# A change to a kernel

A Trainium2 kernel in raw Bass. Each change is traced through the code before it is run; then its result is given, and at the end why.

## The inputs

The reference program's inputs, by name, type and shape:

~~~text
L0_attn_x: float32 [4, 1024, 256]
L0_attn_W_in: float32 [256, 560]
L0_attn_b_in: float32 [560]
L0_attn_A_log: float32 [16]
L0_attn_W_out: float32 [256, 256]
L0_attn_b_out: float32 [256]
L0_ffn_Wg_s: float32 [512, 256]
L0_ffn_Wu_s: float32 [512, 256]
L0_ffn_Wd_s: float32 [256, 512]
L0_ffn_Wg: float32 [8, 512, 256]
L0_ffn_Wu: float32 [8, 512, 256]
L0_ffn_Wd: float32 [8, 256, 512]
L0_ffn_Wr: float32 [8, 256]
L0_ffn_rb: float32 [8]
L1_attn_Wqkv: float32 [256, 768]
L1_attn_bqkv: float32 [768]
L1_attn_Wout: float32 [256, 256]
L1_attn_bout: float32 [256]
L1_ffn_w_router: float32 [256, 8]
L1_ffn_wi: float32 [8, 256, 1024]
L1_ffn_wo: float32 [8, 1024, 256]
~~~

## The kernel

This version passes the check below. Parts that the changes do not touch are left out, as marked.

~~~python
import concourse.bass as bass
from concourse import mybir
from concourse.alu_op_type import AluOpType as ALU
from contextlib import ExitStack
F32 = mybir.dt.float32
BF16 = mybir.dt.bfloat16
F22 = mybir.dt.float32r
I32 = mybir.dt.int32
ACT = mybir.ActivationFunctionType
AX = mybir.AxisListType
P = 128
BATCH, SEQ, D = 4, 1024, 256
# ... lines 13 to 16 left out
E = 8
# ... lines 18 to 23 left out
HEADS, HD = 16, 16
# ... lines 25 to 27 left out
        self.engine, self.sem, self.n = engine, sem, 0
# ... lines 29 to 35 left out
    def sb(self, name, shape, dt=F32):
        return self.stack.enter_context(self.nc.sbuf_tensor(name, shape, dt))
# ... lines 38 to 67 left out
def pipelined(engine, count, produce, consume, ahead=1, unroll=2, first=0):
# ... lines 69 to 81 left out
def by_twos(engine, count, step, first=0):
# ... lines 83 to 87 left out
def reusable(i):
    return i + 1
# ... lines 90 to 96 left out
def norm_route_and_scan(nc, signals, x_src, X, st, xnT, xn_dram, wr_src, bias, const, route, tables, w, weights, experts):
    L, G, TG = 0, 1, NT
    NC = 2 * NT
    NCE = E * NC
# ... lines 101 to 122 left out
    with phase(nc, signals) as stack:
# ... lines 124 to 131 left out
        CT = NT // CHUNKS
# ... lines 133 to 136 left out
        T = m.sb(f"totals0", [P, NCE])
# ... lines 138 to 140 left out
        after = m.sb(f"block_after0", [P, BLOCKS0, E])
# ... lines 142 to 173 left out
        z_done, z_ready, o_done, o_read = m.sem("z_done"), m.sem("z_ready"), m.sem("gelu_o_done"), m.sem("gelu_o_read")
# ... lines 175 to 180 left out
        exp_wanted, exp_ready = m.sem(f"exp_wanted0"), m.sem(f"exp_ready0")
# ... lines 182 to 184 left out
        ps = stack.enter_context(nc.psum_tensor(f"ps_route0", [P, 8, 512], F32))
# ... lines 186 to 193 left out
        def _(sp):
            def load_x(c):
                part = slice(c * CT, (c + 1) * CT)
# ... lines 197 to 314 left out
        def _(act):
# ... lines 316 to 323 left out
            def copy(i):
                s = i % 2
                act.wait_ge(xt_done, made(i))
                act.wait_ge(lg_done, reusable(i))
                nc.scalar.copy(xt[s][:], ps_xt[s]).then_inc(xt_ready, 1)
                nc.scalar.copy(xnT[:, :, bass.ts(i, P)], ps_xt[s]).then_inc(xt_kept, 1)
# ... lines 330 to 363 left out
        def _(dve):
# ... lines 365 to 413 left out
            for i in range(NT):
                c, at = i // CT + 1, i % CT
# ... lines 416 to 434 left out
            gate = route["gate"][:].rearrange("p (k t) -> p k t", k=2)
# ... lines 436 to 493 left out
                V.tensor_scalar(placed[s][:, :, 0, :], hot_block[s][:], const["part_no"], None, ALU.mult)
# ... lines 495 to 518 left out
def shared_expert(nc, signals, X, xnT, w, route, y_dram, stats):
    N = 512
    IC = I0 // P
    GROUPS = TOK // N
    with phase(nc, signals) as stack:
# ... lines 524 to 542 left out
        ps = stack.enter_context(nc.psum_tensor("ps_shared", [P, 8, 512], F32))
# ... lines 544 to 626 left out
        def _(dve):
# ... lines 628 to 636 left out
            def gate(g, i):
# ... lines 638 to 661 left out
                        last = V.scalar_tensor_tensor(X[:, tile, :], back[:, s, k, t, :], route["gate"][:, bass.ds(tile + k * NT, 1)],
                                                      X[:, tile, :], ALU.mult, ALU.add)
# ... lines 664 to 678 left out
def routed_experts(nc, signals, X, w, route, xn_dram, y_dram, const):
    IC = I0 // P
    with phase(nc, signals) as stack:
# ... lines 682 to 695 left out
        ps = stack.enter_context(nc.psum_tensor("ps_routed", [P, 8, 512], F32))
# ... lines 697 to 712 left out
        def _(pool):
            def gather(i, s, turn):
                pool.wait_ge(xt_done, reusable(i))
                nc.gpsimd.tensor_copy(ids[s][:], route["token"][:, bass.ds(i, 1)]).then_inc(ids_ready, 1)
# ... lines 717 to 728 left out
        def _(pe):
# ... lines 730 to 733 left out
            def turn_rows(i, s, turn):
                pe.wait_ge(gathered[s], turn * 16 + 16)
# ... lines 736 to 739 left out
            def turn_hidden(i, s, turn):
                pe.wait_ge(h_ready, made(i))
                pe.wait_ge(ht_ready, reusable(i))
# ... lines 743 to 745 left out
            def up(i, s, turn):
                e = pe.value_load(route["expert"][0:1, bass.ds(i, 1)], min_val=0, max_val=E - 1)
                pe.wait_ge(h_ready, reusable(i))
                pe.wait_ge(xt_ready, made(i))
                for bank, wt, sem in ((s, wg, g_done), (2 + s, wu, u_done)):
# ... lines 751 to 778 left out
        def _(act):
# ... lines 780 to 782 left out
            def copy_rows(i, s):
                act.wait_ge(xt_done, made(i))
                act.wait_ge(u_done, reusable(i))
                nc.scalar.copy(xt[s][:], ps_xt).then_inc(xt_ready, 1)
            def silu(i, s):
                act.wait_ge(g_done, i + 1)
                act.wait_ge(h_ready, reusable(i))
                nc.scalar.activation(sg[s][:], ps[:, s, :], ACT.Silu).then_inc(silu_ready, 1)
            def copy_result(i, s, turn):
                act.wait_ge(y_done, made(i))
                act.wait_ge(y_stored[s], storable(turn))
                nc.scalar.copy(yr[s][:], ps_y).then_inc(y_ready, 1)
# ... lines 795 to 806 left out
        def _(dve):
            dve.sem_inc(h_ready, 2)
            dve.sem_inc(ht_ready, 2)
            def gated(i, s, turn):
                dve.wait_ge(silu_ready, made(i))
                dve.wait_ge(u_done, made(i))
                dve.wait_ge(ht_done, reusable(i))
                nc.vector.tensor_tensor(h[s][:], sg[s][:], ps[:, 2 + s, :], ALU.mult).then_inc(h_ready, 1)
            def turned(i, s, turn):
                dve.wait_ge(ht_done, made(i))
                dve.wait_ge(y_done, reusable(i))
# ... lines 818 to 829 left out
def norm_route_and_qk(nc, signals, X, st, xnT, xn_dram, wr_src, const, route, v_out, w, q_dram, k_dram, bias_dram, start):
    L, G, TG = 1, G1, NT // G1
    NC = 2 * NT
    NCE = E * NC
    NB = BLOCKS1
    N = 512
    RT = 2 * HC
# ... lines 837 to 839 left out
    with phase(nc, signals) as stack:
# ... lines 841 to 858 left out
        T = m.sb("totals1", [P, NCE])
# ... lines 860 to 879 left out
        part = [m.sb(f"qk_part{s}", [P, 2, RT, N], F22) for s in range(2)]
# ... lines 881 to 884 left out
        qk_done, high_ready, low_ready = m.sem("qk_done"), m.sem("qk_high_ready"), m.sem("qk_low_ready")
# ... lines 886 to 893 left out
        exp_wanted, exp_ready = m.sem("exp_wanted1"), m.sem("exp_ready1")
# ... lines 895 to 897 left out
        ps = stack.enter_context(nc.psum_tensor("ps_route1", [P, 8, 512], F32))
# ... lines 899 to 904 left out
        def _(sp):
# ... lines 906 to 916 left out
            def store(i, s, turn):
                sp.wait_ge(xn_ready, i + 1)
                sp.dma_start(xn_dram[bass.ts(i, P), :], xn[s][:]).then_inc(xn_stored[s], 16)
# ... lines 920 to 927 left out
            def store_qk(g, s, turn):
                for part_no, ready, count in ((0, high_ready, g * RT + RT), (1, low_ready, g * RT + RT + BANKS)):
                    sp.wait_ge(ready, count)
                    for dram, tile in ((q_dram, 0), (k_dram, HC)):
                        dst = dram[part_no, bass.ds(turn * HEADS, HEADS), :, s * N:(s + 1) * N].rearrange("(c h) d t -> (h d) c t", c=HC)
                        sp.dma_start(dst, part[s][:, part_no, tile:tile + HC, :].bitcast(F32)).then_inc(qk_stored[s], 16)
# ... lines 934 to 946 left out
        def _(pe):
# ... lines 948 to 950 left out
            def transpose(i, n, turn):
                s = n % 2
                pe.wait_ge(xn_ready, i + 1)
                pe.wait_ge(xt_kept, reusable(i))
# ... lines 955 to 957 left out
            def logits(i, n, turn):
                s = n % 2
                pe.wait_ge(xt_ready, made(i))
                pe.wait_ge(lg_read, reusable(i))
# ... lines 962 to 997 left out
        def _(act):
            act.sem_inc(xt_ready, 2)
            act.sem_inc(xt_kept, 2)
            def copy(i, s, turn):
                act.wait_ge(xt_done, made(i))
                act.wait_ge(lg_done, reusable(i))
                nc.scalar.copy(xt[s][:], ps_xt[s]).then_inc(xt_ready, 1)
                nc.scalar.copy(xnT[:, :, bass.ts(i, P)], ps_xt[s]).then_inc(xt_kept, 1)
# ... lines 1006 to 1009 left out
            nc.scalar.activation(A2[:], A1[:], ACT.Exp).then_inc(exp_ready, 1)
            act.wait_ge(bias_loaded, 16)
            nc.scalar.copy(bias_cut[:], bias_rows[:]).then_inc(bias_ready, 1)
            act.wait_ge(scaled, 2)
            for n in range(GROUPS * RT):
# ... lines 1015 to 1018 left out
                nc.scalar.activation(part[g % 2][:, 0, r, :], ps[:, n % BANKS, :], ACT.Identity, bias=bqk[:, r:r + 1]).then_inc(high_ready, 1)
        @block.vector
        def _(dve):
# ... lines 1022 to 1040 left out
            def normalise(i, n, turn):
                if not isinstance(i, int) or i >= XN:
                    dve.wait_ge(xt_done, i - XN + 3)
                dve.wait_ge(xn_stored[n], storable(turn))
                V.tensor_scalar(xn[n][:], X[:, i, :], mean[:, bass.ds(i, 1)], rstd[:, bass.ds(i, 1)],
                                ALU.subtract, ALU.mult).then_inc(xn_ready, 1)
# ... lines 1047 to 1064 left out
            def low(n):
                g, r = n // RT, n % RT
                dve.wait_ge(high_ready, n + 1)
                V.scalar_tensor_tensor(part[g % 2][:, 1, r, :], ps[:, n % BANKS, :], bqk[:, r:r + 1], part[g % 2][:, 0, r, :],
                                       ALU.add, ALU.subtract).then_inc(low_ready, 1)
            full = [P, NT, E]
            step(V.reduce_max(pick[:], LG[:], AX.X))
            V.tensor_tensor(A1[:], LG[:], spread(pick[:], 2, full), ALU.subtract).then_inc(exp_wanted, 1)
            dve.wait_ge(exp_ready, 1)
# ... lines 1074 to 1077 left out
            gate = route["gate"][:].rearrange("p (g k t) -> p g k t", g=G, k=2)
# ... lines 1079 to 1117 left out
            step(V.tensor_tensor(route["gate"][:], route["gate"][:], keep[:], ALU.mult))
# ... lines 1119 to 1128 left out
            def one_hots(i):
                s, cols = i % 2, slice(i * W, (i + 1) * W)
# ... lines 1131 to 1134 left out
                V.tensor_scalar(placed[s][:, :, 0, :], hot_block[s][:], const["part_no"], None, ALU.mult)
# ... lines 1136 to 1142 left out
            step(V.tensor_copy(T[:, 0:2 * NB], ps_table))
            step(V.scalar_tensor_tensor(route["token"][:, 0:NB], table[:, 1, :], float(P), table[:, 0, :], ALU.mult, ALU.add))
            dve.sem_inc(token_ready, 1)
PART_ROWS = 3 * HD
BIAS_ROWS, MAX_ROWS = 4, 2
FIRST_ROWS = PART_ROWS + BIAS_ROWS
STACK = FIRST_ROWS + MAX_ROWS
ROW_TILE = P // 2
K_ROWS = 2 * (BIAS_ROWS + MAX_ROWS)
SLOPES = HEADS // 2
UNIT = (1.0, 0.7071067690849304)
QT = SEQ // P
PAIRS = BATCH * HEADS // 2
# ... lines 1156 to 1162 stand in the diff
FIRST_TABLES = 16 * 3
def slope_of(p):
    return p % SLOPES
def head_rows(h, first=0, count=STACK):
    return slice(h * ROW_TILE + first, h * ROW_TILE + first + count)
def attention_start(nc, signals, m, q_dram, k_dram, bias_dram, w):
    q = m.sb("q_stack0", [P, SEQ])
    k = m.sb("k_stack0", [P, 2, SEQ])
    tri_k = m.sb("tri_by_key0", [P, 2, P], BF16)
    tri_q = m.sb("tri_by_query", [P, 2, P], BF16)
    stack_loaded, tables_loaded = signals.sem("first_stack_loaded"), signals.sem("first_attn_tables_loaded")
    def rows(sp, q, loaded):
        for h in range(2):
            sp.dma_start(q[head_rows(h, PART_ROWS, BIAS_ROWS), :], bias_dram[SLOPES * K_ROWS:, :]).then_inc(loaded, 16)
    def load(sp, p, q, k, tri_k, loaded):
        both_sides = lambda ap: ap.rearrange("o d t -> (o d) t").unsqueeze(1).to_broadcast([HD, 2, SEQ])
        for h in range(2):
            bh = bass.ds(p * 2 + h, 1)
            sp.dma_start(q[head_rows(h, 0, 2 * HD), :], q_dram[0, bh].to_broadcast([2, HD, SEQ])).then_inc(loaded, 16)
            sp.dma_start(q[head_rows(h, 2 * HD, HD), :], q_dram[1, bh].rearrange("o d t -> (o d) t")).then_inc(loaded, 16)
            for n, part_no in enumerate((0, 1, 0)):
                sp.dma_start(k[head_rows(h, n * HD, HD), :, :], both_sides(k_dram[part_no, bh])).then_inc(loaded, 16)
            sp.dma_start(k[head_rows(h, PART_ROWS, BIAS_ROWS + MAX_ROWS), :, :],
                         bias_dram[bass.ds(slope_of(p) * K_ROWS, K_ROWS), :].rearrange("(r a) t -> r a t", a=2)).then_inc(loaded, 16)
        sp.dma_start(tri_k[:].rearrange("p a q -> p (a q)"),
                     w["tri_by_key"][bass.ds(slope_of(p), 1)].rearrange("o p q -> (o p) q")).then_inc(loaded, 16)
    def ahead(sp):
        sp.dma_start(tri_q[:].rearrange("p a q -> p (a q)"), w["tri_by_query"]).then_inc(tables_loaded, 16)
        rows(sp, q, tables_loaded)
        load(sp, 0, q, k, tri_k, stack_loaded)
    return {"q": q, "k": k, "tri_k": tri_k, "tri_q": tri_q, "stack_loaded": stack_loaded, "tables_loaded": tables_loaded,
            "rows": rows, "load": load, "ahead": ahead}
def attention(nc, signals, X, v, q_dram, k_dram, bias_dram, o_dram, s_dram, r_dram, route, y_dram, w, const, start, spare, w_out, out):
# ... lines 1196 to 1198 left out
    BESIDE = QT - 1
    LATE_HEADS = (HEADS - 2, 2)
    UNITS = 2 * QT
    SCORES = 4 * QT
    with phase(nc, signals) as stack:
        m = stack.memory
        qs = [start["q"]] + [m.sb(f"q_stack{s}", [P, SEQ]) for s in range(1, RING)]
        ks = [start["k"]] + [m.sb(f"k_stack{s}", [P, 2, SEQ]) for s in range(1, RING)]
# ... lines 1207 to 1213 stand in the diff
        osb = [m.sb(f"o_stage{s}", [P, 512]) for s in range(2)]
        tri_q = start["tri_q"]
        tables_loaded, first_tables = m.sem("attn_tables_loaded"), start["tables_loaded"]
        stack_loaded, max_loaded = [start["stack_loaded"]] + m.sems("stack_loaded", RING - 1), m.sems("max_loaded", 2)
        ones_ready, v_ready = m.sem("ones_ready"), m.sem("v_staged")
        s1_done, s1_read = m.sem("s1_done"), m.sem("s1_read")
        topmost_ready, high_ready, neg_ready, turned = (
            m.sem("topmost_ready"), m.sem("top_high_ready"), m.sem("neg_ready"), m.sem("neg_turned"))
        s2_done, exp_ready, pv_done = m.sem("s2_done"), m.sem("exp_ready"), m.sem("pv_done")
        o_read, o_stored = m.sem("o_read"), m.sems("o_stored", 2)
        ids = [[m.sb(f"moe_from{k}_{s}", [P, 1], I32) for s in range(2)] for k in range(2)]
        rows = [[m.sb(f"moe_rows{k}_{s}", [P, D]) for s in range(2)] for k in range(2)]
        part = m.sb("moe_part", [P, D])
# ... lines 1227 to 1229 left out
        late = [(m.sb(f"late_sums{n}", [heads * QT, P]), m.sb(f"late_inverse{n}", [heads * QT, P])) for n, heads in enumerate(LATE_HEADS)]
# ... lines 1231 to 1233 left out
        o_rows = [ks[b][:] for b in range(EARLY)]
# ... lines 1235 to 1242 left out
        ps = stack.enter_context(nc.psum_tensor("ps_attn", [P, 8, 512], F32))
        block = stack.block.enter_context(nc.Block())
        MAX_LOADS = 16 * 8
        STORES = 16 * 8
        TABLES = 16 * 2 * (RING - 1)
        def over_pairs(engine, body):
            with engine.Fori(0, PAIRS // RING - 1) as j:
                for s in range(RING):
                    body(j * RING + s, s, j)
            for s in range(RING):
                body(PAIRS - RING + s, s, PAIRS // RING - 1, RING - 1 - s)
        def ahead(kb, more):
            at = [(1, u) for u in range(LEAD, UNITS)] + [(2, u) for u in range(LEAD)]
            return [(d, u) for d, u in at[2 * kb:2 * kb + 2] if d <= more]
        @block.sync
        def _(sp):
            for s in range(1, RING):
                start["rows"](sp, qs[s], tables_loaded)
            def load(p, s):
                start["load"](sp, p, qs[s], ks[s], tri_k[s], stack_loaded[s])
            def maxima(p, s):
                sp.wait_ge(turned, p + 1)
                for h in range(2):
                    for i in range(4):
                        at = 32 * i + 2 * QT * h
                        dst = qs[s][head_rows(h, FIRST_ROWS, MAX_ROWS), :].rearrange("n (b c) -> n b c", c=P)[:, :, 32 * i:32 * i + 32]
                        sp.dma_start(dst, negT[at:at + 2 * QT, :]).then_inc(max_loaded[s % 2], 16)
            def store(p, s):
                sp.wait_ge(o_read, p + 2)
                for h in range(2):
                    for half in range(2):
                        at = 32 * (2 * half + h)
                        cols = slice(half * 512, (half + 1) * 512)
                        sp.dma_start(o_dram[bass.ds(p * 2 * HD + h * HD, HD), cols], osb[s % 2][at:at + HD, :]).then_inc(o_stored[s % 2], 16)
# ... lines 1277 to 1290 stand in the diff
            def load_inverse(b):
                for c in range(HC):
                    h0 = b * HEADS + c * HPT
# ... lines 1294 to 1299 left out
            def late_heads(n):
                h0 = EARLY * HEADS + n * LATE_HEADS[0]
                return slice(h0, h0 + LATE_HEADS[n])
# ... lines 1303 to 1316 left out
            with sp.Fori(0, EARLY * 2) as j:
                for s in range(RING):
                    body(j * RING + s, s)
            for s in range(RING):
                p = EARLY * 8 + s
                maxima(p + 1, (s + 1) % RING)
                if s == 0:
                    for n in range(2):
                        sp.wait_ge(o_stored[n], STORES * (1 + EARLY * 4))
# ... lines 1326 to 1329 left out
                    sp.dma_start(r_dram[0:EARLY * HEADS, :].rearrange("h (a t) -> (h a) t", t=512), inverse[:]).then_inc(inverse_stored, 16)
                if s == 2:
                    sp.wait_ge(inverse_stored, 16)
# ... lines 1333 to 1348 stand in the diff
            load_late_sums(0)
            load_late_rows(0)
            load_late_inverse(0)
            store(PAIRS - 1, RING - 1)
            sp.wait_ge(o_stored[1], STORES * (1 + PAIRS // 2))
# ... lines 1354 to 1357 left out
        def _(pool):
            for s in range(2):
                nc.gpsimd.memset(vs[s][:], 1.0).then_inc(ones_ready, 1)
            pool.wait_ge(ones_ready, 2)
            def stage(p, s):
                for h in range(2):
# ... lines 1364 to 1369 stand in the diff
                for k in range(2):
                    last = nc.gpsimd.tensor_copy(ids[k][s][:], route["dest"][:, bass.ds(t + t // TG * TG + k * TG, 1)])
                last.then_inc(ids_ready, 1)
                pool.wait_ge(ids_ready, t + 1)
                pool.sem_inc(gathers, 1)
                for k in range(2):
                    nc.gpsimd.indirect_dma_start(rows[k][s][:], None, y_dram,
                                                 bass.IndirectOffsetOnAxis(ap=ids[k][s][:, 0:1], axis=0)
                                                 ).then_inc(gathered[k][s], 16)
            def body(p, s, turn, more=2):
                gather(p, s % 2)
# ... lines 1381 to 1387 stand in the diff
            if lo < min(cut, hi):
# ... lines 1389 to 1395 stand in the diff
            if max(cut, lo) < hi:
                out.append((0, max(cut, lo), hi))
            if lo < min(cut, hi):
                out.append((1, lo, min(cut, hi)))
            return out
        @block.tensor
        def _(pe):
# ... lines 1403 to 1444 stand in the diff
                if kb == 0:
                    pe.wait_ge(v_ready, p + 1)
                    pe.wait_ge(o_read, p + 1)
                for half in range(2):
                    for h in range(2):
                        c = 2 * half + h
                        last = T.matmul(ps[32 * c:32 * c + 32, 6, :], vs[s % 2][:, h, kb, :], prob[kb % 2][:, c, :],
                                        start=(kb == 0), stop=(kb == QT - 1))
                last.then_inc(pv_done, 1)
# ... lines 1454 to 1465 stand in the diff
                    pe.wait_ge(s1_read, PAIRS * UNITS + 2)
                if t % QT == 0:
                    pe.wait_ge(o_ready, t // QT + 1 + t // (EARLY * QT))
                if t % 2 == 0 and t >= 8:
                    pe.wait_ge(y_read, t // 2 - 3)
                for c in range(HC):
                    last = T.matmul(ps[:, t // 2 % 4, t % 2 * D:t % 2 * D + D], inv[t // QT][:, c, t % QT * P:(t % QT + 1) * P], wo[:, c, :],
                                    start=(c == 0), stop=(c == HC - 1))
# ... lines 1474 to 1484 stand in the diff
                    scores(p, s, kb, more)
                    if kb > 0:
                        values(p, s, kb - 1)
                        if p == PAIRS - 1:
                            out_tile(kb - 1)
                    elif p > 0:
                        values(p - 1, (p - 1) % RING, QT - 1)
            values(PAIRS - 1, (PAIRS - 1) % RING, QT - 1)
            for t in range(BESIDE, NT):
                out_tile(t)
# ... lines 1495 to 1511 stand in the diff
            act.wait_ge(out_stored, OUT_UNITS * 16)
        @block.vector
# ... lines 1514 to 1558 stand in the diff
                dve.wait_ge(inv_loaded[b], 16 * HC)
                V.tensor_tensor(inv[b], o_rows[b], inv[b], ALU.mult).then_inc(o_ready, 1)
            def divide_late(n, parts):
                dve.wait_ge(late_loaded[n], 16 * 2 * len(parts))
                for c, a, b in parts:
                    last = V.tensor_tensor(inv[EARLY][a:b, c, :], late_rows[a:b, c, :], inv[EARLY][a:b, c, :], ALU.mult)
                last.then_inc(o_ready, 1)
            def add_out(u):
                dve.wait_ge(y_done, 2 * u + 2)
# ... lines 1568 to 1587 stand in the diff
                if p == EARLY * 8 + 1:
                    dve.wait_ge(sums_loaded, 16)
                    V.reciprocal(inverse[:], sums[:]).then_inc(inverse_ready, 1)
                if p == PAIRS - 2:
                    divide(0)
                if p == PAIRS - 1:
                    divide(1)
                    dve.wait_ge(sums_loaded, 32)
                    V.reciprocal(late[0][1][:], late[0][0][:]).then_inc(inverse_ready, 1)
                    add_out(0)
# ... lines 1598 to 1604 stand in the diff
            V.reciprocal(late[1][1][:], late[1][0][:]).then_inc(inverse_ready, 1)
            for u in range(4, EARLY * 4 - 2):
                add_out(u)
# ... lines 1608 to 1612 left out
def capacity_start(nc, signals, m, w, route, xn_dram):
# ... lines 1614 to 1622 left out
    def load(sp, e):
        if not isinstance(e, int) or e > 0:
            sp.wait_ge(wi_low, e + 1)
        sp.dma_start(raw_i[:], w["i"][:, bass.ds(e, 1), :, :].rearrange("p o c n -> p (o c) n")).then_inc(wi_loaded, 16)
        if not isinstance(e, int) or e > 0:
            sp.wait_ge(wo_low, e + 1)
        sp.dma_start(raw_o[:], w["o"][:, bass.ds(e, 1), :, :].rearrange("p o c n -> p (o c) n")).then_inc(wo_loaded, 16)
    def gather(pool, j):
        if not isinstance(j, int) or j > 0:
            pool.wait_ge(xt_done, j * PB + 1)
        nc.gpsimd.tensor_copy(ids[:], route["token"][:, bass.ts(j, PB)]).then_inc(ids_ready, 1)
# ... lines 1634 to 1640 left out
def capacity_experts(nc, signals, X, start, y_dram, b_out, const, attention_first):
# ... lines 1642 to 1645 left out
    with phase(nc, signals) as stack:
# ... lines 1647 to 1660 left out
        ps = stack.enter_context(nc.psum_tensor("ps_moe1", [P, 8, 512], F32))
# ... lines 1662 to 1665 left out
        def over_pairs(engine, body):
            with engine.Fori(0, E // 2 - 1) as j:
                body(j, True)
            body(E // 2 - 1, False)
# ... lines 1670 to 1725 left out
        def _(act):
            def high_rows(j):
                act.wait_ge(h_done, j * 2 * FC + 2 * FC)
                for n in range(PB):
                    act.wait_ge(xt_done, j * PB + n + 2)
                    nc.scalar.copy(xt["high"][:, :, n * P:(n + 1) * P], ps_xt[n % 2]).then_inc(xt_high, 1)
            def high_weights(e, s):
                act.wait_ge(wi_loaded, e * 16 + 16)
                act.wait_ge(h_done, e * FC + FC)
                nc.scalar.copy(wi[s]["high"][:], raw_i[:]).then_inc(wi_high, 1)
                act.wait_ge(wo_loaded, e * 16 + 16)
                act.wait_ge(y_done, reusable(e))
                nc.scalar.copy(wo[s]["high"][:], raw_o[:]).then_inc(wo_high, 1)
# ... lines 1739 to 1755 left out
        def _(dve):
# ... lines 1757 to 1762 left out
            def low_rows(j):
                dve.wait_ge(h_done, j * 2 * FC + 2 * FC)
                for n in range(PB):
                    dve.wait_ge(xt_high, j * PB + n + 1)
                    V.tensor_tensor(xt["low"][:, :, n * P:(n + 1) * P], ps_xt[n % 2], xt["high"][:, :, n * P:(n + 1) * P],
                                    ALU.subtract).then_inc(xt_low, 1)
            def low_weights(e, s):
                dve.wait_ge(wi_high, e + 1)
                dve.wait_ge(h_done, e * FC + FC)
                V.tensor_tensor(wi[s]["low"][:], raw_i[:], wi[s]["high"][:], ALU.subtract).then_inc(wi_low, 1)
                dve.wait_ge(wo_high, e + 1)
                dve.wait_ge(y_done, reusable(e))
                V.tensor_tensor(wo[s]["low"][:], raw_o[:], wo[s]["high"][:], ALU.subtract).then_inc(wo_low, 1)
            def low_hidden(j, s):
                e = j * 2 + s
                dve.wait_ge(y_done, e + 2)
                for f in range(FC):
                    dve.wait_ge(h_high, e * FC + f + 1)
                    V.scalar_tensor_tensor(h["low"][:, f, :], ps_h(f), 0.0, h["high"][:, f, :], ALU.max, ALU.subtract).then_inc(h_low, 1)
            def rows(j, s):
# ... lines 1783 to 1800 left out
        def _(sp):
# ... lines 1802 to 1804 left out
            def store(e, s, turn):
                sp.wait_ge(y_ready, e + 2)
                for c, (first, skip) in enumerate(CH):
                    sp.dma_start(y_dram[bass.ds(e * SLOTS1 + (first + skip), P - skip), :], yr[s][skip:P, c, :]).then_inc(y_stored[s], 16)
# ... lines 1809 to 1822 left out
def program(nc, a, out):
    with ExitStack() as stack:
        m = Memory(nc, stack)
        X = m.sb("x", [P, NT, D])
        stats = m.sb("stats", [P, NT, 6])
        const, tables0 = constant_tables(nc, m, a)
        route = {
            "gate": m.sb("gate", [P, 2 * NT]),
# ... lines 1831 to 1852 left out
        q_dram = nc.dram_tensor("q_dram", (2, BATCH * HEADS, HD, SEQ), F32, kind="Internal").ap()
        k_dram = nc.dram_tensor("k_dram", (2, BATCH * HEADS, HD, SEQ), F32, kind="Internal").ap()
        bias_dram = nc.dram_tensor("bias_rows_dram", a["bias_rows"].shape, F32, kind="Internal").ap()
# ... lines 1856 to 1858 left out
        with Signals(nc, m, clear=False) as signals:
            with ExitStack() as second:
# ... lines 1861 to 1874 left out
                first = attention_start(nc, signals, mv, q_dram, k_dram, bias_dram, a)
# ... lines 1876 to 1894 left out
def constant_arrays():
    import numpy as np
    f, bf = np.float32, mybir.dt.np(BF16)
    rows = lambda v: np.ascontiguousarray(np.broadcast_to(np.asarray(v, f).reshape(1, -1), (P, np.asarray(v).size)))
    p = np.arange(P)
    c = {
# ... lines 1901 to 1903 left out
        "expert_no": rows(np.tile(np.arange(E), NT)),
# ... lines 1905 to 1929 left out
    step = np.arange(2)[None, :] * ROW_TILE + (p % ROW_TILE)[:, None]
    c["tri_by_query"] = (p[None, None, :] <= step[:, :, None]).reshape(P, -1).astype(bf)
    after = (step[:, :, None] < p[None, None, :]).astype(f)
    c["tri_by_key"] = (-2 * slope[:, None, None, None] * after[None]).reshape(SLOPES, P, -1).astype(bf)
    return c
def kernel(**inputs):
# ... lines 1936 to 1940 left out
    turned = lambda v: np.ascontiguousarray(np.swapaxes(v, -1, -2))
# ... lines 1942 to 1969 left out
~~~

## The check

Each version is built for the chip and then run in the instruction-level simulator with its race detector on. The run must end, and the outputs must be finite and agree with the reference within bounds. A version can fail by a data race, a semaphore race, a deadlock, NaN or inf, wrong values, a read of memory that it has not written, or a refusal by the build. The simulator fills memory that was never written with NaN and refuses most reads of bytes that still belong to an earlier tile.

## Change 1, to the kernel above

~~~diff
--- before.py
+++ after.py
@@ -1156,7 +1156,7 @@
 RING = 4
 assert PAIRS == NT and PAIRS % RING == 0
 TG = NT // G1
-LEAD = 8
+LEAD = 10
 SCORE_BANKS = (4, 5, 7)
 EXP_BASE = 4
 STACK_LOADS = 16 * 13
@@ -1207,7 +1207,7 @@
         tri_k = [start["tri_k"]] + [m.sb(f"tri_by_key{s}", [P, 2, P], BF16) for s in range(1, RING)]
         vs = [m.sb(f"v_stage{s}", [P, 2, QT, 2 * HD]) for s in range(2)]
         prob = [m.sb(f"prob{n}", [P, 4, 512]) for n in range(2)]
-        top = m.sb("top", [P, 2, 2, QT])
+        top = [m.sb(f"top{n}", [P, 2, 2, QT]) for n in range(2)]
         topmost = m.sb("topmost", [P, 2, QT])
         neg = m.sb("neg_top", [P, 2, 2, QT], F22)
         negT = m.sb("neg_top_t", [P, 4 * QT])
@@ -1277,14 +1277,14 @@
                         sp.dma_start(s_dram[bass.ds(p * 2 + h, 1), cols], osb[s % 2][at + HD:at + HD + 1, :]).then_inc(o_stored[s % 2], 16)
             for s in range(2):
                 sp.sem_inc(o_stored[s], STORES)
-            for p in range(1, RING):
+            for p in range(1, RING - 1):
                 load(p, p)
                 if p == 1:
                     maxima(0, 0)
             def body(p, s):
                 maxima(p + 1, (s + 1) % RING)
-                sp.wait_ge(pv_done, p * QT + QT + 2)
-                load(p + RING, s)
+                sp.wait_ge(pv_done, p * QT + 2)
+                load(p + RING - 1, (s + RING - 1) % RING)
                 store(p, s)
             def load_rows(b):
                 sp.dma_start(o_rows[b], o_dram[b * D:(b + 1) * D, :].rearrange("(c p) t -> p c t", p=P)).then_inc(o_loaded[b], 16)
@@ -1333,16 +1333,21 @@
                     load_inverse(0)
                 if s == 3:
                     load_inverse(1)
-                sp.wait_ge(pv_done, p * QT + QT + 2)
-                load(p + RING, s)
+                sp.wait_ge(pv_done, p * QT + 2)
+                load(p + RING - 1, (s + RING - 1) % RING)
                 store(p, s)
             for s in range(RING - 1):
                 p = PAIRS - RING + s
                 maxima(p + 1, s + 1)
+                sp.wait_ge(pv_done, p * QT + 2)
                 if s == 0:
+                    load(p + RING - 1, RING - 1)
                     load_inverse(2)
-                sp.wait_ge(pv_done, p * QT + QT + 2)
-                load_rows(s)
+                else:
+                    load_rows(s - 1)
+                if s == RING - 2:
+                    sp.wait_ge(pv_done, p * QT + QT + 2)
+                    load_rows(s)
                 store(p, s)
             for n in range(2):
                 sp.wait_ge(o_stored[n], STORES * (1 + PAIRS // 2 - n))
@@ -1364,6 +1369,15 @@
                     col = (p % (HEADS // 2)) * (2 * HD) + h * HD
                     last = nc.gpsimd.tensor_copy(vs[s][:, h, :, 0:HD], v[:, bass.ds((p // (HEADS // 2)) * QT, QT), bass.ds(col, HD)])
                 last.then_inc(v_ready, 1)
+            def negate(p, n):
+                pool.wait_ge(s1_read, p * UNITS + UNITS + 2)
+                nc.gpsimd.tensor_tensor(topmost[:], top[n][:, 0, :, :], top[n][:, 1, :, :], ALU.max).then_inc(topmost_ready, 1)
+                pool.wait_ge(topmost_ready, p + 1)
+                if n != 0 or not isinstance(p, int) or p > 0:
+                    pool.wait_ge(turned, p)
+                nc.gpsimd.tensor_scalar(neg[:, :, 0, :], topmost[:], -1.0, None, ALU.mult).then_inc(high_ready, 1)
+                pool.wait_ge(high_ready, p + 1)
+                nc.gpsimd.scalar_tensor_tensor(neg[:, :, 1, :], topmost[:], -1.0, neg[:, :, 0, :], ALU.mult, ALU.subtract).then_inc(neg_ready, 1)
             stage(0, 0)
             def gather(t, s):
                 pool.wait_ge(rows_used, t + 1)
@@ -1381,7 +1395,13 @@
                 if more:
                     pool.wait_ge(pv_done, p * QT + 2)
                     stage(p + 1, (s + 1) % 2)
+                    negate(p + 1, (s + 1) % 2)
+            negate(0, 0)
             over_pairs(pool, body)
+        def unit_of(u):
+            qb, n = u // 2, u % 2
+            kb = (qb - LEAD // 2) % QT
+            return qb, (qb // 4 + kb // 4 + n) % 2
         def first_ranges(qb, half):
             lo, hi, cut = half * 512, half * 512 + 512, P * (qb + 1)
             out = []
@@ -1389,7 +1409,7 @@
                 out.append((0, lo, min(cut, hi)))
             if max(cut, lo) < hi:
                 out.append((1, max(cut, lo), hi))
-            return out
+            return out[::-1]
         def second_ranges(kb, half):
             lo, hi, cut = half * 512, half * 512 + 512, kb * P
             out = []
@@ -1403,42 +1423,46 @@
             T = nc.tensor
             pe.wait_ge(first_tables, FIRST_TABLES)
             pe.sem_inc(pv_done, 2)
-            def first(p, s, u):
-                qb, half = u // 2, u % 2
-                pe.wait_ge(s1_read, reusable(p * UNITS + u))
-                for n, (side, a, b) in enumerate(first_ranges(qb, half)):
-                    for h in range(2):
-                        tile = head_rows(h, 0, FIRST_ROWS)
-                        last = T.matmul(ps[:, 2 * half + h, a - half * 512:b - half * 512], qs[s][tile, qb * P:(qb + 1) * P].bitcast(F22),
-                                        ks[s][tile, side, a:b].bitcast(F22), start=n == 0, stop=True, skip_group_check=True)
-                if half == qb // 4:
-                    for part_no in range(2):
-                        for h in range(2):
-                            tile = head_rows(h, 0, ROW_TILE)
-                            after = slice(part_no * ROW_TILE, P)
-                            last = T.matmul(ps[:, 2 * half + h, qb % 4 * P + after.start:qb % 4 * P + P], tri_q[tile, part_no, :],
-                                            tri_k[s][tile, part_no, after], start=False, stop=True, skip_group_check=True)
-                last.then_inc(s1_done, 1)
+            def query_major(p, u, h, step):
+                s, (qb, half) = p % RING, unit_of(u)
+                bank = ps[:, 2 * (u % 2) + h, :]
+                ranges, diagonal = first_ranges(qb, half), half == qb // 4
+                if step < len(ranges):
+                    side, a, b = ranges[step]
+                    tile = head_rows(h, 0, FIRST_ROWS)
+                    mm = T.matmul(bank[:, a - half * 512:b - half * 512], qs[s][tile, qb * P:(qb + 1) * P].bitcast(F22),
+                                  ks[s][tile, side, a:b].bitcast(F22), start=step == 0, stop=True, skip_group_check=True)
+                elif diagonal and step >= 2:
+                    tile = head_rows(h, 0, ROW_TILE)
+                    at, after = qb % 4 * P, slice((step - 2) * ROW_TILE, P)
+                    mm = T.matmul(bank[:, at + after.start:at + P], tri_q[tile, step - 2, :], tri_k[s][tile, step - 2, after],
+                                  start=False, stop=True, skip_group_check=True)
+                if h == 0 and step == (3 if diagonal else len(ranges) - 1):
+                    mm.then_inc(s1_done, 1)
             def score_free(p, u):
                 before = u - 3 if u >= 3 else (-2, -1, -3)[u]
                 return p * SCORES + before + 1 + EXP_BASE
-            def second(p, s, kb, half):
-                u = (kb * 2 + half) * 2
-                banks = [SCORE_BANKS[(u + h) % 3] for h in range(2)]
-                pe.wait_ge(exp_ready, score_free(p, u + 1))
-                for n, (side, a, b) in enumerate(second_ranges(kb, half)):
-                    for h in range(2):
-                        tile = head_rows(h)
-                        last = T.matmul(ps[:, banks[h], a - half * 512:b - half * 512], ks[s][tile, side, kb * P:(kb + 1) * P].bitcast(F22),
-                                        qs[s][tile, a:b].bitcast(F22), start=n == 0, stop=True, skip_group_check=True)
-                if half == kb // 4:
-                    for part_no in range(2):
-                        for h in range(2):
-                            tile = head_rows(h, 0, ROW_TILE)
-                            before = slice(0, (part_no + 1) * ROW_TILE)
-                            last = T.matmul(ps[:, banks[h], kb % 4 * P:kb % 4 * P + before.stop], tri_k[s][tile, part_no, :],
-                                            tri_q[tile, part_no, before], start=False, stop=True, skip_group_check=True)
-                last.then_inc(s2_done, 1)
+            def key_major(p, u, step):
+                s, kb, half, h = p % RING, u // 4, u // 2 % 2, u % 2
+                bank = ps[:, SCORE_BANKS[u % 3], :]
+                ranges, diagonal = second_ranges(kb, half), half == kb // 4
+                if step < len(ranges):
+                    side, a, b = ranges[step]
+                    tile = head_rows(h)
+                    mm = T.matmul(bank[:, a - half * 512:b - half * 512], ks[s][tile, side, kb * P:(kb + 1) * P].bitcast(F22),
+                                  qs[s][tile, a:b].bitcast(F22), start=step == 0, stop=True, skip_group_check=True)
+                elif diagonal and step >= 2:
+                    tile = head_rows(h, 0, ROW_TILE)
+                    at, upto = kb % 4 * P, slice(0, (step - 1) * ROW_TILE)
+                    mm = T.matmul(bank[:, at:at + upto.stop], tri_k[s][tile, step - 2, :], tri_q[tile, step - 2, upto],
+                                  start=False, stop=True, skip_group_check=True)
+                if step == (3 if diagonal else len(ranges) - 1):
+                    mm.then_inc(s2_done, 1)
+            def first(p, u):
+                pe.wait_ge(s1_read, reusable(p * UNITS + u))
+                for step in range(4):
+                    query_major(p, u, 1, step)
+                    query_major(p, u, 0, step)
             def values(p, s, kb):
                 n = p * QT + kb
                 pe.wait_ge(exp_ready, n * 4 + 4 + EXP_BASE)
@@ -1454,12 +1478,20 @@
             def scores(p, s, kb, more):
                 if kb == 0:
                     pe.wait_ge(max_loaded[s % 2], (p // 2) * MAX_LOADS + MAX_LOADS)
-                second(p, s, kb, 0)
-                for d, u in ahead(kb, more):
-                    if u == 0:
-                        pe.wait_ge(stack_loaded[(p + d) % RING], ((p + d) // RING + 1) * STACK_LOADS)
-                    first(p + d, (p + d) % RING, u)
-                second(p, s, kb, 1)
+                units = ahead(kb, more)
+                for half in range(2):
+                    if units:
+                        d, u = units[half]
+                        if u == 0:
+                            pe.wait_ge(stack_loaded[(p + d) % RING], ((p + d) // RING + 1) * STACK_LOADS)
+                        pe.wait_ge(s1_read, reusable((p + d) * UNITS + u))
+                    for h in range(2):
+                        c = kb * 4 + half * 2 + h
+                        pe.wait_ge(exp_ready, score_free(p, c))
+                        for step in range(4):
+                            key_major(p, c, step)
+                            if units:
+                                query_major(p + d, u, 1 - h, step)
             def out_tile(t):
                 if t == 0:
                     pe.wait_ge(wo_loaded, 16)
@@ -1474,11 +1506,11 @@
                 last.then_inc(y_done, 1)
             pe.wait_ge(stack_loaded[0], STACK_LOADS)
             for u in range(UNITS):
-                first(0, 0, u)
+                first(0, u)
             pe.wait_ge(tables_loaded, TABLES)
             pe.wait_ge(stack_loaded[1], STACK_LOADS)
             for u in range(LEAD):
-                first(1, 1, u)
+                first(1, u)
             for p in range(PAIRS):
                 s, more = p % RING, PAIRS - 1 - p
                 for kb in range(QT):
@@ -1495,17 +1527,23 @@
         @block.scalar
         def _(act):
             act.sem_inc(exp_ready, EXP_BASE)
-            def body(p, s, turn, more=2):
+            act.sem_inc(o_read, 1)
+            def keep_output(p):
+                act.wait_ge(pv_done, p * QT + QT + 2)
+                act.wait_ge(o_stored[p % 2], (p // 2) * STORES + STORES)
+                nc.scalar.copy(osb[p % 2][:], ps[:, 6, :]).then_inc(o_read, 1)
+            for p in range(PAIRS):
                 for kb in range(QT):
+                    if kb == 1 and p > 0:
+                        keep_output(p - 1)
                     for c in range(4):
                         u = kb * 4 + c
-                        if c % 2 == 0:
-                            act.wait_ge(s2_done, (p * SCORES + u) // 2 + 1)
+                        act.wait_ge(s2_done, p * SCORES + u + 1)
                         if c == 0:
                             act.wait_ge(pv_done, reusable(p * QT + kb))
                         nc.scalar.activation(prob[kb % 2][:, c, :], ps[:, SCORE_BANKS[u % 3], :], ACT.Exp,
                                              scale=UNIT[c % 2]).then_inc(exp_ready, 1)
-            over_pairs(act, body)
+            keep_output(PAIRS - 1)
             for u in range(OUT_UNITS):
                 act.wait_ge(y_read, u + 1)
                 act.dma_start(out[:, 2 * u:2 * u + 2, :], X[:, 2 * u:2 * u + 2, :]).then_inc(out_stored, 16)
@@ -1514,45 +1552,37 @@
         def _(dve):
             V = nc.vector
             dve.sem_inc(s1_read, 2)
-            dve.sem_inc(o_read, 1)
             dve.sem_inc(rows_used, 2)
-            def add_expert_rows(t, s):
-                col = t + t // TG * TG
+            def add_first_rows(t, s):
                 dve.wait_ge(rows_used, t + 2)
                 dve.wait_ge(gathered[0][s], t // 2 * 16 + 16)
-                V.scalar_tensor_tensor(part[:], rows[0][s][:], route["gate"][:, bass.ds(col, 1)], X[:, bass.ds(t, 1), :],
+                V.scalar_tensor_tensor(part[:], rows[0][s][:], route["gate"][:, bass.ds(t + t // TG * TG, 1)], X[:, bass.ds(t, 1), :],
                                        ALU.mult, ALU.add).then_inc(first_added, 1)
+            def add_second_rows(t, s):
                 dve.wait_ge(gathered[1][s], t // 2 * 16 + 16)
                 dve.wait_ge(first_added, t + 1)
-                V.scalar_tensor_tensor(X[:, bass.ds(t, 1), :], rows[1][s][:], route["gate"][:, bass.ds(col + TG, 1)], part[:],
+                V.scalar_tensor_tensor(X[:, bass.ds(t, 1), :], rows[1][s][:], route["gate"][:, bass.ds(t + t // TG * TG + TG, 1)], part[:],
                                        ALU.mult, ALU.add).then_inc(rows_used, 1)
-            def maximum(p, u):
-                qb, half = u // 2, u % 2
+            def maximum(p, n, u):
                 dve.wait_ge(s1_done, p * UNITS + u + 1)
-                V.reduce_max(top[:, half, :, qb], ps[:, 2 * half:2 * half + 2, :], AX.X).then_inc(s1_read, 1)
-            def negate(p):
-                dve.wait_ge(s1_read, p * UNITS + UNITS + 2)
-                V.tensor_tensor(topmost[:], top[:, 0, :, :], top[:, 1, :, :], ALU.max).then_inc(topmost_ready, 1)
-                dve.wait_ge(topmost_ready, p + 1)
-                V.tensor_scalar(neg[:, :, 0, :], topmost[:], -1.0, None, ALU.mult).then_inc(high_ready, 1)
-                dve.wait_ge(high_ready, p + 1)
-                V.scalar_tensor_tensor(neg[:, :, 1, :], topmost[:], -1.0, neg[:, :, 0, :], ALU.mult, ALU.subtract).then_inc(neg_ready, 1)
-            def turn_maxima(p):
+                V.reduce_max(top[n][:, u % 2, :, u // 2], ps[:, 2 * (u % 2):2 * (u % 2) + 2, :], AX.X).then_inc(s1_read, 1)
+            def turn_maxima(p, s):
                 dve.wait_ge(neg_ready, p + 1)
+                if not isinstance(p, int) or p > 0:
+                    dve.wait_ge(max_loaded[(s - 1) % 2], ((p - 1) // 2) * MAX_LOADS + MAX_LOADS)
                 V.transpose(negT[:], neg[:].rearrange("p h a q -> p (h a q)").bitcast(F32)).then_inc(turned, 1)
             def maxima(p, s, kb, more):
                 for d, u in ahead(kb, more):
-                    maximum(p + d, u)
-                    if (d, u) == (1, UNITS - 1):
-                        negate(p + 1)
-                        dve.wait_ge(max_loaded[s % 2], (p // 2) * MAX_LOADS + MAX_LOADS)
-                        turn_maxima(p + 1)
+                    if (d, u) == (2, 0):
+                        dve.wait_ge(topmost_ready, p + 1)
+                    maximum(p + d, (s + d) % 2, u)
+                if kb == UNITS // 2 - LEAD // 2 and more:
+                    turn_maxima(p + 1, s + 1)
             for u in range(UNITS):
-                maximum(0, u)
-            negate(0)
-            turn_maxima(0)
+                maximum(0, 0, u)
+            turn_maxima(0, 0)
             for u in range(LEAD):
-                maximum(1, u)
+                maximum(1, 1, u)
             maxima(0, 0, 0, 2)
             def divide(b):
                 dve.wait_ge(o_loaded[b], 16)
@@ -1568,20 +1598,18 @@
                 dve.wait_ge(rows_used, 2 * u + 4)
                 V.tensor_tensor(X[:, 2 * u:2 * u + 2, :].rearrange("p a d -> p (a d)"), ps[:, u % 4, :],
                                 X[:, 2 * u:2 * u + 2, :].rearrange("p a d -> p (a d)"), ALU.add).then_inc(y_read, 1)
-            def keep_o(p, s):
-                dve.wait_ge(pv_done, p * QT + QT + 2)
-                dve.wait_ge(o_stored[s % 2], (p // 2) * STORES + STORES)
-                V.tensor_copy(osb[s % 2][:], ps[:, 6, :]).then_inc(o_read, 1)
             def body(p, s, more=2):
                 for kb in range(1, QT):
                     maxima(p, s, kb, more)
-                add_expert_rows(p, s % 2)
+                    if kb == 5:
+                        add_first_rows(p, s % 2)
+                    if kb == 6:
+                        add_second_rows(p, s % 2)
                 if more:
                     maxima(p + 1, (s + 1) % RING, 0, 2 if more == 2 and not isinstance(p, int) else min(2, more - 1))
             with dve.Fori(0, PAIRS // RING - 2) as j:
                 for s in range(RING):
                     body(j * RING + s, s)
-                    keep_o(j * RING + s, s)
             for p in range(EARLY * 8, PAIRS):
                 s = p % RING
                 body(p, s, min(RING - 1, PAIRS - 1 - p))
@@ -1598,7 +1626,6 @@
                     divide(2)
                     add_out(1)
                     divide_late(0, ((0, 0, P), (1, 0, P - 2 * HD)))
-                keep_o(p, s)
             add_out(2)
             add_out(3)
             dve.wait_ge(sums_loaded, 48)
~~~

### Trace

1. Hunks in order.
 - LEAD 8→10.
 - `top` becomes two buffers.
 - SP preloads slots 1 and 2 only, then loads pair p+3 after `pv_done >= p*QT + 2`.
 - The SP tail moves `load_rows` and `load_inverse(2)`.
 - `negate` moves to Pool (`top`, `topmost`, `neg`; `topmost_ready`, `high_ready`, `neg_ready`, `turned`).
 - `unit_of` is new, and `first_ranges` is reversed.
 - PE matmuls are cut into interleaved steps (banks 0-3 and 4, 5, 7), with `s2_done` per score.
 - ACT is unrolled and takes `keep_output` (bank 6, `osb`, `o_read`).
 - DVE splits the row adds, drops `negate` and `keep_o`, and guards `top` and `negT`.

2. LEAD. UNITS=16, so `ahead` lists (1,10..15),(2,0..9). kb=0 gives 10,11; kb=2 gives 14,15; kb=3 gives (2,0),(2,1); kb=7 gives (2,8),(2,9). Does the filter `d <= more` ever leave one entry, breaking `units[half]`? LEAD is even, so both entries share d. The list has two entries or none.

3. `top`. Pair p uses `top[p%2]`: prologue pairs 0 and 1 use 0 and 1, later ones `(s + d) % 2`. Can pair p+2 overwrite pair p before Pool reads it? At (2,0) DVE waits `topmost_ready >= p + 1`, which the max of `negate(p)` gives. Growth is 128 bytes per partition, so no sum is needed.

4. SP loads. In `body(p)` the slot loaded is (p-1)%4. `pv_done` starts at 2, so `p*QT + 2` means `values(p-1, 7)` is complete. That follows `scores(p-1, 7)` on PE, and the Trainium skill's TensorE page says matmuls start and complete in program order. All reads of the old stacks are finished. At p=0 the wait is met at once and slot 3 is unused. At p=27 slot 2 receives pair 30; at p=28 slot 3 receives pair 31. PE needs stack p+2 at kb=3 of pair p, and it was issued in `body(p-1)`, before `store(p-1)`. Pairs 1 and 2 come from the prologue.

5. SP tail. p=29 waits for pair 28 and loads `ks[0]`; p=30 waits for pair 29 and loads `ks[1]`, then waits 250 for pair 30 and loads `ks[2]`. Each slot's last pair is 28, 29, 30. `load_inverse(2)` comes after `pv_done >= 226`, later than before. The storage of `inv` and `late_rows` is left out; pair 30 is still over before the late loads.

6. Pool `negate`. All operands are in SBUF: `top` and `topmost` fp32 [P,2,8], `neg` float32r. No PSUM is touched, so Pool's lack of a PSUM port does not matter. The Trainium skill does not say that `scalar_tensor_tensor` is barred from Pool; this remains a small build doubt. `s1_read >= p*16 + 18` gives all 16 maxima of pair p. The sum and both halves are separated by `topmost_ready` and `high_ready` waits. `neg` reuse waits `turned >= p`, meaning turn p-1. `topmost` reuse: could the last read of p-1 still run? `turn_maxima(p-1)` waits `neg_ready >= p` before DVE performs pair p's last maxima (u=15), so the `s1_read` wait implies it. For pair 0, `turn_maxima(0, 0)` precedes `maximum(1, ...)`.

7. `negT`. `turn_maxima(p+1, s+1)` waits `max_loaded[s % 2] >= (p//2)*128 + 128`, pair p's eight copies. With p=0 that is 128 on index 0; p=1 gives 128 on index 1; s=3 gives index 1, the odd pair. At most one pair's maxima are in flight, so the count is not mixed.

8. `unit_of`. With LEAD//2=5, qb=0 gives kb=3 and halves n; qb=1 gives kb=4 and halves 1-n. Both halves of every qb occur. `top` and the banks use u%2 and the maximum merges both, so the swap is harmless. In `scores` the unit has qb=(kb+5)%8, and its diagonal occurs when n equals kb//4, as on the key side.

9. Query steps. Step 0 clears the bits of its bank, and a second range with `start=False` overwrites because its bits are clear; the PSUM page of the Trainium skill states both. For qb=0, half 0 the order is (1,128,512), then (0,0,128), then diagonal adds at columns 0:128 and 64:128. At qb=3 only one range exists; step 1 emits nothing, and steps 2 and 3 do. Off-diagonal halves have one range, so step 0 sets `mm` and increments. Head 1 runs before head 0, so the head-0 increment covers both banks by program order. Bank reuse waits `reusable(g)`=g+1 with base 2, so unit g-2 has been read.

10. Key steps. kb=0, half 0 has one range and steps 2 and 3 with widths 64 and 128, equal to the old widths. Score u waits for u-3: u=0,1,2 point to 30,31,29 of the previous pair, the same banks. ACT waits `p*32 + u + 1` with one increment per score. Can two row tiles write one bank together? Interleaved streams use heads h and 1-h in disjoint banks; query banks keep one head, and score banks change head only after an ACT read. This closes.

11. ACT. For p=1, after four exponentials ACT waits `pv_done >= 10`, values(0,7), which PE issues after scores(1,0). Scores(1,0) needs at most the exponential u=0 of pair 1, already queued. Scores(1,1) needs u=4, after the copy; PE has issued values(0,7) by then. `values(1,0)` waits `o_read >= 2`, the base 1 plus this copy. `osb` reuse: p=2 waits 256, base plus store(0). No cycle. At the end `keep_output(31)` gives `o_read`=33, as `store(31)` needs. Banks 4, 5, 6, 7 are disjoint from DVE's 0-3.

12. Cycle DVE–Pool–PE. At kb=3 DVE awaits `neg_ready`. Pool needs `gather(p)` (row add p-2), `stage(p+1)` (`pv_done >= p*8+2`, after scores(p,0)) and maxima up to kb=2. None needs later DVE work. `stage` overwrites the vs buffer of p-1, finished at that count. The row adds at kb=5 and 6 need the gather of p, issued earlier in Pool's same body; `part` is guarded by `rows_used` and `first_added`. At p=30 `more`=1: units 10..15 of pair 31, then `turn_maxima(31)`; PE has the same list.

13. Output end. At p=31 PE awaits `o_ready` from `divide(0)`, run by DVE after body(30); its rows were requested at p=29. `divide(1)` gets its rows after the wait for pair 29. `store(30)` needs `keep_output(30)`, ACT work free of DVE's divides. Banks 0-3 are reused only after `s1_read >= 514`.

14. No step leads to a failure. The riskiest new access is the early reload of slot p-1, closed by `sp.wait_ge(pv_done, p * QT + 2)` with PE's order. Pool's `top` reads are closed by the `s1_read` and `topmost_ready` waits. The remaining doubt is the build's view of the Pool instruction and the unseen aliases. The forecast is a pass.

Verdict before the run: it passes the check (chance of passing: 83 in 100).

### Result

The version was refused by the build.

~~~text
AssertionError: tensor_tensor on nc.gpsimd: max with in0 dt.float32, in1 dt.float32 and out dt.float32 has no Pool-engine datapath: with a floating-point out the Pool engine runs only pow, or add, subtract and mult on floating-point inputs (neuron-cc: NCC_IBIR766 "the Pool engine only supports pow/add/subtract/mult for float TensorTensor", or NCC_IXCG966 / NCC_IXCG083 when in0 is a 32- or 64-bit integer); use nc.vector.tensor_tensor
  line 1904, in program: attention(nc, signals, X, v, q_dram, k_dram, bias_dram, o_dram, s_dram, r_dram, route, y_dram, a, const,
  line 1362, in attention: @block.gpsimd
  line 1399, in _: negate(0, 0)
  line 1374, in negate: nc.gpsimd.tensor_tensor(topmost[:], top[n][:, 0, :, :], top[n][:, 1, :, :], ALU.max).then_inc(topmost_ready, 1)
~~~

## Trying a fix

The message refuses `ALU.max` in `nc.gpsimd.tensor_tensor` with float32 inputs and output: with a floating-point output, Pool's form has only pow, add, subtract and mult. The lines named are `negate(0, 0)` and the `topmost` line in it. The fourth line of the message, the call in `program`, is cut. The change moved `negate` from DVE to Pool and took this maximum with it. Step 6 doubted `scalar_tensor_tensor`, a different instruction. A repair needs the maximum on an engine that has it, after all 16 `reduce_max` of the pair and before Pool negates. DVE writes `top`, so it can merge right after unit 15, and both float32r halves stay on Pool. No other printed Pool compute line uses max; the later halves use mult and subtract.

~~~diff
--- before.py
+++ after.py
@@ -1371,6 +1371,4 @@
                 last.then_inc(v_ready, 1)
             def negate(p, n):
-                pool.wait_ge(s1_read, p * UNITS + UNITS + 2)
-                nc.gpsimd.tensor_tensor(topmost[:], top[n][:, 0, :, :], top[n][:, 1, :, :], ALU.max).then_inc(topmost_ready, 1)
                 pool.wait_ge(topmost_ready, p + 1)
                 if n != 0 or not isinstance(p, int) or p > 0:
@@ -1567,4 +1565,7 @@
                 dve.wait_ge(s1_done, p * UNITS + u + 1)
                 V.reduce_max(top[n][:, u % 2, :, u // 2], ps[:, 2 * (u % 2):2 * (u % 2) + 2, :], AX.X).then_inc(s1_read, 1)
+            def merge(p, n):
+                dve.wait_ge(s1_read, p * UNITS + UNITS + 2)
+                V.tensor_tensor(topmost[:], top[n][:, 0, :, :], top[n][:, 1, :, :], ALU.max).then_inc(topmost_ready, 1)
             def turn_maxima(p, s):
                 dve.wait_ge(neg_ready, p + 1)
@@ -1577,8 +1578,11 @@
                         dve.wait_ge(topmost_ready, p + 1)
                     maximum(p + d, (s + d) % 2, u)
+                    if (d, u) == (1, UNITS - 1):
+                        merge(p + 1, (s + 1) % 2)
                 if kb == UNITS // 2 - LEAD // 2 and more:
                     turn_maxima(p + 1, s + 1)
             for u in range(UNITS):
                 maximum(0, 0, u)
+            merge(0, 0)
             turn_maxima(0, 0)
             for u in range(LEAD):
~~~

DVE has run this maximum before. `merge(p+1)` comes at kb=2, when `s1_read` holds exactly base 2 plus all units through that pair, so its wait needs no later DVE work. `turn_maxima(p)` has already waited for `neg_ready`, so Pool has finished the previous `topmost`. Pool still waits for `topmost_ready` before it negates. The main risk is a hidden refusal of Pool's `scalar_tensor_tensor`; its operations are mult and subtract, which leaves a pass somewhat more likely than not. Chance of passing: 62 in 100.

The patched version was refused by the build.

~~~text
ValueError: I-6406: Engine Pool is invalid for TensorScalarPtr instruction. Must be DVE. A scalar_tensor_tensor runs only on the Vector engine (DVE), and the compiler refuses the program. Use nc.vector.scalar_tensor_tensor
  line 1908, in program: attention(nc, signals, X, v, q_dram, k_dram, bias_dram, o_dram, s_dram, r_dram, route, y_dram, a, const,
  line 1362, in attention: @block.gpsimd
  line 1397, in _: negate(0, 0)
  line 1378, in negate: nc.gpsimd.scalar_tensor_tensor(neg[:, :, 1, :], topmost[:], -1.0, neg[:, :, 0, :], ALU.mult, ALU.subtract).then_inc(neg_ready, 1)
~~~

### A second try, on top of the first

The first cause is gone: the build now passes the place of the old `tensor_tensor` line and stops at a second fault that it hid. Step 6's doubt about this instruction proves right. The message says `scalar_tensor_tensor` runs only on DVE; the line refused is the write of `neg[:, :, 1, :]` in `negate`, whatever its mult and subtract. The change moved this line too from DVE to Pool. A repair that keeps this instruction must run it on DVE, here after Pool has written `neg[:, :, 0, :]`, and before the transpose. `turn_maxima` is that place: it waits `high_ready`, writes the low half, then waits for its own `neg_ready`. The high half stays on Pool, as the change intended. No other printed Pool line uses this instruction. The fourth line of the message is cut.

~~~diff
--- before.py
+++ after.py
@@ -1375,6 +1375,4 @@
                     pool.wait_ge(turned, p)
                 nc.gpsimd.tensor_scalar(neg[:, :, 0, :], topmost[:], -1.0, None, ALU.mult).then_inc(high_ready, 1)
-                pool.wait_ge(high_ready, p + 1)
-                nc.gpsimd.scalar_tensor_tensor(neg[:, :, 1, :], topmost[:], -1.0, neg[:, :, 0, :], ALU.mult, ALU.subtract).then_inc(neg_ready, 1)
             stage(0, 0)
             def gather(t, s):
@@ -1569,4 +1567,6 @@
                 V.tensor_tensor(topmost[:], top[n][:, 0, :, :], top[n][:, 1, :, :], ALU.max).then_inc(topmost_ready, 1)
             def turn_maxima(p, s):
+                dve.wait_ge(high_ready, p + 1)
+                V.scalar_tensor_tensor(neg[:, :, 1, :], topmost[:], -1.0, neg[:, :, 0, :], ALU.mult, ALU.subtract).then_inc(neg_ready, 1)
                 dve.wait_ge(neg_ready, p + 1)
                 if not isinstance(p, int) or p > 0:
~~~

Pool writes the high half only after `turned >= p`, so DVE's `high_ready` wait also orders the new low half after the previous transpose. `merge(p+1)` follows `turn_maxima(p)`, whose `neg_ready` wait ends the last read of `topmost`. Each semaphore still rises once per pair, and `high_ready` needs no later DVE work. The build has already passed the place of Pool's `tensor_scalar` call here, before it stopped. What remains is its float32r result and the left-out aliases behind the moved loads, so a pass is likely. Chance of passing: 76 in 100.

The patched version passed the check.

The passing run confirms that the build accepts the high half on Pool and that the new order holds in the simulator; the patched version was not run on a chip. The patch cures the fault for the check. It gives up the maximum and low half on Pool. The DVE `topmost_ready` wait before unit (2, 0) is now redundant. Both tries say "fourth line"; the `program` call is on the second.

## Why change 1 failed

What each engine may run decides the case. The first message bars a float maximum in Pool's `tensor_tensor`; the second leaves `scalar_tensor_tensor` to the Vector engine alone, whatever its ALU operations. Before the change both instructions were issued through `V`, and that alone kept them legal. Semaphore counts and timing play no part in either refusal.

On a chip. The build refuses this version, so no program exists and nothing reaches a chip.

The trace in hindsight. Step 6 went wrong, and so did step 14's "No step leads to a failure". Step 6 closed legality on the operands' memory and dtypes and never tested `ALU.max` on that engine; it calls that maximum "The sum". Its "small build doubt" about `scalar_tensor_tensor` was right, as the second run shows, but step 14 still forecast a pass on it.

The printed code had the warning signs: `ALU.max` on F32 tiles, moved from `V` to `nc.gpsimd`. The Pool operations printed in this phase before the change are `memset`, `tensor_copy` and an indirect DMA, so none of them vouches for either instruction. The exact rules come from the messages.

The counts in steps 5, 11 and 13 recompute correctly: 226 and 250 for `pv_done`, 33 for `o_read` and 514 for `s1_read`. They could not matter to the first run, because the build ended first. Step 5's "later than before" does not hold: before the change SP had already waited for `pv_done >= 226` at p=27, ahead of `load_inverse(2)`.

To carry over. When a change moves a Vector instruction to Pool, check that Pool has the instruction at all, and then the ALU operation against the dtypes. By these messages a float `tensor_tensor` there may be only pow, add, subtract or mult, and `scalar_tensor_tensor` runs only on the Vector engine. A doubt about one such instruction calls for a check of every instruction moved with it.
